# A change to a kernel

A Trainium2 kernel in Tile for eight cores. Each change is traced through the code before it is run; then its result is given, and at the end why.

## The inputs

From the reference program:

~~~python
kernel_name = 'mk_seq_postln_d1_jaxref_r8_38d937'
~~~

The reference program's inputs, by name, type and shape, before any split over the cores:

~~~text
L0_attn_u: bfloat16 [4, 1024, 128]
L0_attn_W_in: bfloat16 [256, 128]
L0_attn_log_lambda: bfloat16 [256]
L0_attn_W_out: bfloat16 [128, 256]
L0_attn_D: bfloat16 [128]
L0_ffn_ln1_w: bfloat16 [128]
L0_ffn_ln2_w: bfloat16 [128]
L0_ffn_Wq: bfloat16 [128, 128]
L0_ffn_bq: bfloat16 [128]
L0_ffn_Wk: bfloat16 [128, 32]
L0_ffn_bk: bfloat16 [32]
L0_ffn_Wv: bfloat16 [128, 32]
L0_ffn_bv: bfloat16 [32]
L0_ffn_qn_w: bfloat16 [8]
L0_ffn_kn_w: bfloat16 [8]
L0_ffn_Wg: bfloat16 [8, 8]
L0_ffn_bg: bfloat16 [8]
L0_ffn_Wo: bfloat16 [128, 128]
L0_ffn_bo: bfloat16 [128]
L0_ffn_Wr: bfloat16 [128, 8]
L0_ffn_br: bfloat16 [8]
L0_ffn_W1: bfloat16 [8, 128, 512]
L0_ffn_b1: bfloat16 [8, 512]
L0_ffn_W2: bfloat16 [8, 256, 128]
L0_ffn_b2: bfloat16 [8, 128]
~~~

## The kernel

This version passes the check below.

~~~python
import numpy as np
import ml_dtypes
import concourse.bass as bass
from concourse import mybir
BF = mybir.dt.bfloat16
F32 = mybir.dt.float32
I32 = mybir.dt.int32
ACTF = mybir.ActivationFunctionType
ALU = mybir.AluOpType
P = 128
NEG = -1.0e30
LIM = 60.0
LIM_BITS = int(np.float32((LIM / 8.0 ** 0.5) ** 0.5).view(np.int32))
def input_shard_spec():
    return {"L0_attn_u": (("core_a", "core_b"), None, None)}
def _tables():
    inv_freq = 1.0 / 10000.0 ** (np.arange(0, 8, 2, dtype=np.float64) / 8.0)
    rope = np.zeros((2, P, 4, 2, 3, 8), np.float32)
    p = np.arange(P)
    for par in range(2):
        for c in range(4):
            toks = [128 * (2 * c + p // 64) + 64 * par + p % 64]
            for b in range(2):
                half = np.where(p < 64, par, 1 - par)
                toks.append(128 * (2 * c + b) + 64 * half + p % 64)
            for h in range(3):
                f = toks[h][:, None] * inv_freq[None, :]
                rope[par, :, c, 0, h, :] = np.concatenate([np.cos(f), np.cos(f)], 1)
                rope[par, :, c, 1, h, :] = np.concatenate([-np.sin(f), np.sin(f)], 1)
    kmask = np.zeros((2, P, 1), np.float32)
    kmask[0, 64:] = 1.0
    bdmask = (p[:, None] // 8 == p[None, :] // 8).astype(np.float32)
    rep = (np.arange(8)[:, None] == p[None, :] % 8).astype(np.float32)
    return rope, kmask, bdmask, rep
def kernel(tc, ins, outs):
    nc = tc.nc
    bf = ml_dtypes.bfloat16
    rope_np, kmask_np, bd_np, rep_np = _tables()
    rk_np = np.concatenate([rope_np.reshape(2, P, 192), kmask_np], 2)
    rope_d = nc.inline_tensor(rk_np.astype(bf), "rope_c")
    bd_d = nc.inline_tensor(bd_np.astype(bf), "bd_c")
    rep_d = nc.inline_tensor(rep_np.astype(bf), "rep_c")
    u, W_in, ll, W_out, D = (ins["L0_attn_" + n] for n in ("u", "W_in", "log_lambda", "W_out", "D"))
    (ln1_w, ln2_w, Wq, bq, Wk, bk, Wv, bv, qn_w, kn_w, Wg, bg, Wo, bo, Wr, br, W1, b1, W2, b2) = (
        ins["L0_ffn_" + n]
        for n in "ln1_w ln2_w Wq bq Wk bk Wv bv qn_w kn_w Wg bg Wo bo Wr br W1 b1 W2 b2".split()
    )
    out = outs[0]
    E_ = mybir.EngineType
    V, S, G, T = nc.vector, nc.scalar, nc.gpsimd, nc.tensor
    def col(ap):
        return ap[:].unsqueeze(1)
    def row(ap, n=P):
        return ap[:].partition_broadcast(n)
    with (
        tc.sbuf_pool(name="const", bufs=1) as cp,
        tc.sbuf_pool(name="work", bufs=2) as wp,
        tc.sbuf_pool(name="pt", bufs=4) as pp,
        tc.psum_pool(name="ps_s", bufs=2) as ps_s,
        tc.psum_pool(name="ps_a", bufs=1) as ps_a,
        tc.psum_pool(name="ps_m", bufs=3) as ps_m,
    ):
        def mm(o, l, r, start=True, stop=True, **k):
            return T.matmul(o, l, r, start=start, stop=stop, skip_group_check=True, **k)
        def psm(shape, dt=F32):
            return ps_m.tile(shape, dt, name="psm", tag="psm")
        def ct(shape, dt, name):
            return cp.tile(shape, dt, name=name)
        u_nat = ct([P, 8, P], BF, "u_nat")
        uv = u[0].rearrange("(b p) d -> p b d", p=P)
        win_nat = ct([P, 2, P], BF, "win_nat")
        wout_nat = ct([P, P, 2], BF, "wout_nat")
        llt = ct([P, 2], BF, "llt")
        Dt = ct([P, 1], BF, "Dt")
        l1 = ct([P, 2], BF, "l1")
        wqkv_n = ct([P, 192], BF, "wqkv_n")
        bqkv = ct([P, 192], BF, "bqkv")
        wqk = ct([P, 2, 8], BF, "wqk")
        rk = ct([P, 193], BF, "rk")
        sm8 = ct([8, 12], BF, "sm8")
        eyeb = ct([P, P], BF, "eyeb")
        eye = ct([P, P], F32, "eye")
        onec = ct([P, 1], BF, "onec")
        epsc = ct([P, 3], F32, "epsc")
        qpd = ct([P, 4, 4, 128], BF, "qpd")
        kpd = ct([P, 8, 128], BF, "kpd")
        vaug = ct([P, 8, 4, 9], BF, "vaug")
        lam = ct([P, 2], F32, "lam")
        oml = ct([P, 2], F32, "oml")
        el = ct([P, 2], F32, "el")
        winT = ct([P, 256], BF, "winT")
        uT = ct([P, 4, 2, 2, 64], BF, "uT")
        xs = [ct([P, 4, 2, 2, 64], BF, f"xs{h}") for h in range(2)]
        KT = ct([P, 8, 4, P], BF, "KT")
        Q4 = ct([P, 4, 4, P], BF, "Q4")
        x1b = ct([P, 4, P], F32, "x1b")
        x1s = ct([P, 4, P], F32, "x1s")
        rope = ct([P, 4, 2, 24, 8], BF, "rope")
        w8 = ct([P, 8], F32, "w8")
        woc = ct([P, 2, P], BF, "woc")
        wot = ct([P, 2, P], F32, "wot")
        wom = ct([P, 2], F32, "wom")
        Df = ct([P, 2], F32, "Df")
        dc = ct([P, P], BF, "dc")
        l1f = ct([P, 2], F32, "l1f")
        wqkv = ct([P, 192], BF, "wqkv")
        rep = ct([8, P], BF, "rep")
        bdm = ct([P, P], BF, "bdm")
        bo_b = ct([P, P], BF, "bo_b")
        wo_n = ct([P, P], BF, "wo_n")
        wr_n = ct([P, 8], BF, "wr_n")
        br_b = ct([P, 8], BF, "br_b")
        w1 = ct([P, 8, 512], BF, "w1")
        w2 = ct([P, 8, 2, P], BF, "w2")
        b1p = ct([16, 512], BF, "b1p")
        b2p = ct([16, P], BF, "b2p")
        one1 = ct([P, 1], F32, "one1")
        wmax = ct([1, 1], F32, "wmax")
        tri = ct([P, 2, P], F32, "tri")
        smax = ct([P, 4, 16], F32, "smax")
        wz = ct([P, 512], BF, "wz")
        wgr = ct([8, 16, 8], BF, "wgr")
        wgbd = ct([P, P], BF, "wgbd")
        bgn = ct([P, 1], F32, "bgn")
        wrf = ct([P, 8], F32, "wrf")
        gather = [ct([P, 8, P], BF, f"gather{c}") for c in range(4)]
        mine = [ct([P, P], BF, f"mine{c}") for c in range(4)]
        rkv = rk[:, 0:192].rearrange("p (c t h d) -> p c t h d", c=4, t=2, h=3)
        kpv = kpd[:].rearrange("p b (g r) -> p b g r", g=4)
        qpv = qpd[:].rearrange("p c j (g r) -> p c (j g) r", g=4)
        spar = nc.gpsimd.partition_id() % 2
        tpar = nc.tensor.partition_id() % 2
        tpar = nc.tensor.snap(tpar)
        toth = nc.tensor.snap(1 - tpar)
        def half(t, c, sel):
            return t[:, c, :, bass.ds(sel, 1), :]
        def loads():
            D_ = nc.sync.dma_start
            D_(out=u_nat[:, 0:2, :], in_=uv[:, 0:2, :])
            nc.scalar.dma_start(out=wqk[:, 1, :], in_=row(kn_w))
            D_(out=wqk[:, 0, :], in_=row(qn_w))
            nc.scalar.dma_start(out=llt[:], in_=ll[:].rearrange("(p h) -> p h", h=2))
            D_(out=win_nat[:], in_=W_in[:, :].rearrange("(p h) d -> p h d", h=2))
            S.preload_act_table_set("natural_log_exp_and_others")
            D_(out=wout_nat[:], in_=W_out[:, :].rearrange("d (p h) -> d p h", h=2))
            nc.gpsimd.dma_start(
                out=rk[:], in_=rope_d[bass.ds(spar, 1), :, :].rearrange("o p a -> (o p) a"),
            )
            G.memset(qpd[:, 2:4], 0.0)
            D_(out=Dt[:], in_=col(D))
            D_(out=u_nat[:, 2:4, :], in_=uv[:, 2:4, :])
            D_(out=wqkv_n[:, 0:128], in_=Wq[:, :])
            D_(out=wqkv_n[:, 128:160], in_=Wk[:, :])
            D_(out=wqkv_n[:, 160:192], in_=Wv[:, :])
            D_(out=l1[:, 0:1], in_=col(ln1_w))
            D_(out=u_nat[:, 4:6, :], in_=uv[:, 4:6, :])
            D_(out=bqkv[:, 0:128], in_=row(bq))
            D_(out=bqkv[:, 128:160], in_=row(bk))
            D_(out=bqkv[:, 160:192], in_=row(bv))
            D_(out=u_nat[:, 6:8, :], in_=uv[:, 6:8, :])
            D_(out=sm8[:, 2:3], in_=col(bg))
            D_(out=sm8[:, 3:11], in_=Wg[:, :])
            D_(out=rep[:], in_=rep_d[:, :])
            D_(out=bdm[:], in_=bd_d[:, :])
            D_(out=l1[:, 1:2], in_=col(ln2_w))
            D_(out=bo_b[:], in_=row(bo))
            D_(out=wo_n[:], in_=Wo[:, :])
            D_(out=wr_n[:], in_=Wr[:, :])
            D_(out=br_b[:], in_=row(br))
            D_(out=w1[:], in_=W1[:, :, :].rearrange("e d f -> d e f"))
            D_(out=w2[:], in_=W2[:, :, :].rearrange("e (h f) d -> f e h d", h=2))
            D_(out=b1p[0:8, :], in_=b1[:, :])
            D_(out=b2p[8:16, :], in_=b2[:, :])
        def expand_rope(c):
            for t in range(2):
                wr_ = wp.tile([P, 1, 8], F32, name="wr_")
                G.tensor_tensor(wr_[:, 0, :], rkv[:, c, t, 0, :], w8[:], ALU.mult)
                G.tensor_copy(rope[:, c, t, 0:16, :], wr_[:].to_broadcast([P, 16, 8]))
            for t in range(2):
                G.tensor_copy(
                    rope[:, c, t, 16:24, :].rearrange("p (b g) d -> p b g d", b=2),
                    rkv[:, c, t, 1:3, :].unsqueeze(2).to_broadcast([P, 2, 4, 8]),
                )
        heads = {}
        def head_in(c):
            pt = psm([P, 1024], BF)
            for b in range(2):
                T.transpose(pt[:, 128 * b : 128 * b + 128], u_nat[:, 2 * c + b, :], eyeb[:])
            S.activation(uT[:, c].rearrange("p a b c -> p (a b c)"), pt[:, 0:256], ACTF.Copy)
        def head_proj(c):
            heads[c] = ps_s.tile([P, 2, 512], F32, name="hd", tag="sps")
            up = heads[c][:, 1, :].rearrange("p (h t) -> p h t", h=2)
            for h in range(2):
                mm(up[:, h, :], winT[:, 128 * h : 128 * h + 128], uT[:, c].rearrange("p a b c -> p (a b c)"))
        def scan(c, h):
            up = heads[c][:, 1, :].rearrange("p (h t) -> p h t", h=2)
            init = 0.0 if c == 0 else xs[h][:, c - 1, 1, 1, 63:64]
            V.tensor_tensor_scan(
                xs[h][:, c].rearrange("p a b c -> p (a b c)"),
                lam[:, h : h + 1].to_broadcast([P, 256]),
                up[:, h, :], init, ALU.mult, ALU.add,
            )
        def prep(c, lite=False):
            yield 1
            zc = psm([P, 512])
            zcv = zc[:, 0:256].rearrange("p (b s i) -> p b s i", b=2, s=2)
            sels = ((0, tpar), (1, toth))
            for s_, sel in sels:
                mm(zcv[:, :, s_, :], dc[:], half(uT, c, sel), start=(s_ == 0), stop=False)
                mm(zcv[:, :, s_, :], eyeb[:], half(uT, c, sel), start=False, stop=False)
            for h in range(2):
                for s_, sel in sels:
                    mm(zcv[:, :, s_, :], woc[:, h, :], half(xs[h], c, sel), start=False, stop=(h == 1))
            yield 1
            z32 = wp.tile([P, 2, 2, 64], F32, name="z32")
            zv = z32[:].rearrange("p a b c -> p (a b c)")
            if c < 2:
                S.activation(zv, zc[:, 0:256], ACTF.Copy)
            else:
                V.tensor_copy(zv, zc[:, 0:256])
            yield 0
            zof = wp.tile([P, 2, 64], F32, name="zof")
            zcb = wp.tile([P, 3, 2, 64], BF, name="zcb")
            zcv2 = zcb[:].rearrange("p k b i -> p k (b i)")
            zsq = wp.tile([P, 3, 2, 64], BF, name="zsq")
            zsv = zsq[:].rearrange("p k b i -> p k (b i)")
            V.tensor_copy(zcb[:, 0:2].rearrange("p k b i -> p (k b i)"), zv)
            if c < 2:
                S.activation(zsq[:, 0:2].rearrange("p k b i -> p (k b i)"), zv, ACTF.Square)
            else:
                V.tensor_tensor(zsq[:, 0:2].rearrange("p k b i -> p (k b i)"), zv, zv, ALU.mult)
            V.tensor_copy(zcb[:, 2], zcb[:, 0:2, 0, :])
            G.tensor_copy(zof[:], z32[:, :, 0, :])
            yield 1
            G.tensor_copy(zsq[:, 2], zsq[:, 0:2, 0, :])
            qk = zc
            st = zc[:, 256:259]
            zo = zc[:, 260:388]
            for b in range(2):
                mm(st[:, b : b + 1], zsv[:, b], onec[:])
            for b in range(2):
                o = qk[:, 128:256].rearrange("p (t b n) -> p b t n", t=2, b=2)[:, b]
                mm(o, zcv2[:, b], wqkv[:, 128:192].rearrange("p (t n) -> p t n", t=2))
            mm(qk[:, 0:128], zcv2[:, 2], wqkv[:, 0:128])
            mm(st[:, 2:3], zsv[:, 2], onec[:])
            yield 1
            vv = wp.tile([P, 4], F32, name="vv")
            S.activation(vv[:, 0:3], st, ACTF.Ln, scale=1.0 + 1e-6, bias=epsc[:, 0:1])
            av = wp.tile([P, 4], F32, name="av")
            S.activation(av[:, 0:3], vv[:, 0:3], ACTF.Exp, scale=-0.5)
            S.activation(vv[:, 3:4], st[:, 2:3], ACTF.Ln, bias=epsc[:, 1:2])
            S.activation(av[:, 3:4], vv[:, 3:4], ACTF.Exp, scale=-0.5)
            yield 0
            X = wp.tile([P, 192], BF, name="X")
            V.scalar_tensor_tensor(X[:, 0:128], qk[:, 0:128], av[:, 2:3], bqkv[:, 0:128], ALU.mult, ALU.add)
            for b in range(2):
                V.scalar_tensor_tensor(
                    X[:, 128 + 32 * b : 160 + 32 * b], qk[:, 128 + 32 * b : 160 + 32 * b], av[:, b : b + 1],
                    bqkv[:, 128:160], ALU.mult, ALU.add,
                )
            sq = wp.tile([P, 192], BF, name="sq")
            V.tensor_tensor(sq[:], X[:], X[:], ALU.mult)
            t1 = wp.tile([P, 192], BF, name="t1")
            V.tensor_tensor(t1[:], X[:], rope[:, c, 0].rearrange("p h d -> p (h d)"), ALU.mult)
            ss = wp.tile([P, 24], F32, name="ss")
            V.tensor_reduce(ss[:], sq[:].rearrange("p (h d) -> p h d", d=8), mybir.AxisListType.X, ALU.add)
            for b in range(2):
                V.scalar_tensor_tensor(
                    vaug[:, 2 * c + b, :, 0:8],
                    qk[:, 192 + 32 * b : 224 + 32 * b].rearrange("p (g d) -> p g d", d=8), av[:, b : b + 1],
                    bqkv[:, 160:192].rearrange("p (g d) -> p g d", d=8), ALU.mult, ALU.add,
                )
            yield 1
            if not lite:
                T.transpose(zo, zof[:].rearrange("p b i -> p (b i)"), eye[:])
            yield 1
            S.activation(ss[:], ss[:], ACTF.Ln, scale=1.0 / 8, bias=epsc[:, 2:3])
            rr = wp.tile([P, 24], F32, name="rr")
            S.activation(rr[:], ss[:], ACTF.Exp, scale=-0.5)
            t2 = wp.tile([P, 192], BF, name="t2")
            t2v = t2[:].rearrange("p (h a d) -> p h a d", a=2, d=4)
            Xv = X[:].rearrange("p (h a d) -> p h a d", a=2, d=4)
            rv = rope[:, c, 1].rearrange("p h (a d) -> p h a d", a=2)
            for a in range(2):
                V.tensor_tensor(t2v[:, :, a, :], Xv[:, :, 1 - a, :], rv[:, :, a, :], ALU.mult)
            V.tensor_tensor(t1[:], t1[:], t2[:], ALU.add)
            yield 0
            V.tensor_tensor(
                kpv[:, 2 * c : 2 * c + 2, :, 0:8],
                t1[:, 128:192].rearrange("p (b g d) -> p b g d", b=2, d=8),
                rr[:, 16:24].rearrange("p (b g) -> p b g", b=2).unsqueeze(3).to_broadcast([P, 2, 4, 8]),
                ALU.mult,
            )
            V.tensor_tensor(
                qpd[:, c].rearrange("p j (g r) -> p j g r", g=4)[:, :, :, 0:8],
                t1[:, 0:128].rearrange("p (g j d) -> p j g d", j=4, d=8),
                rr[:, 0:16].rearrange("p (g j) -> p j g", j=4).unsqueeze(3).to_broadcast([P, 4, 4, 8]),
                ALU.mult,
            )
            if not lite:
                V.tensor_scalar(x1s[:, c, :], zo, av[:, 3:4], None, ALU.mult)
            yield 1
            tk = psm([P, 1024], BF)
            tq = psm([P, 1024], BF)[:] if c == 0 else tk[:, 256:768]
            for b in range(2):
                T.transpose(tk[:, 128 * b : 128 * b + 128], kpd[:, 2 * c + b, :], eyeb[:])
            for j in range(4):
                T.transpose(tq[:, 128 * j : 128 * j + 128], qpd[:, c, j, :], eyeb[:])
            yield 1
            for g in range(4):
                r = slice(32 * g, 32 * g + 32)
                V.tensor_copy(KT[r, 2 * c : 2 * c + 2, g, :], tk[r, 0:256].rearrange("p (b k) -> p b k", b=2))
            if c == 0:
                S.activation(Q4[:, c].rearrange("p j q -> p (j q)"), tq[:, 0:512], ACTF.Copy)
            else:
                V.tensor_copy(Q4[:, c].rearrange("p j q -> p (j q)"), tq[:, 0:512])
            yield 1
        units = [(c, kb, gp) for c in range(4) for kb in range(2 * c + 2) for gp in range(2)]
        accs, prs, Os, spss = {}, {}, {}, {}
        def score(i):
            c, kb, gp = units[i]
            q0 = 64 if kb == 2 * c + 1 else 0
            sps = spss[i] = ps_s.tile([P, 2, 4, P], F32, name="sps", tag="sps")
            for gi in range(2):
                mm(sps[:, gi, :, q0:128], KT[:, kb, 2 * gp + gi, :], Q4[:, c, :, q0:128])
        def score_bound():
            V.tensor_reduce(wmax[:], wqk[0:1].rearrange("p a b -> p (a b)"), mybir.AxisListType.X, ALU.max,
                            apply_absolute_value=True)
        def big_scores():
            v = nc.values_load(wmax[:].bitcast(I32), engines=[E_.PE, E_.Activation, E_.DVE, E_.Pool])
            return v > LIM_BITS
        def row_max(c):
            for j in range(4):
                for b in range(c + 1):
                    t = ps_s.tile([P, 2, 4, P], F32, name="smx", tag="sps")
                    for k in range(2):
                        mm(t[:, k], Q4[:, c, j, :], KT[:, 2 * b + k, :, :])
                    if b == c:
                        V.tensor_tensor(t[:], t[:], tri[:].unsqueeze(2).to_broadcast([P, 2, 4, P]), ALU.add)
                    V.tensor_reduce(
                        smax[:, b, 4 * j : 4 * j + 4], t[:].rearrange("p b g k -> p g b k"), mybir.AxisListType.XY, ALU.max,
                    )
            V.tensor_reduce(
                qpv[:, c, :, 8], smax[:, 0 : c + 1, :].rearrange("p b h -> p h b"), mybir.AxisListType.X, ALU.max, negate=True,
            )
        def expo(i):
            c, kb, gp = units[i]
            q0 = 64 if kb == 2 * c + 1 else 0
            sps = spss.pop(i)
            pr = prs[i] = pp.tile([P, 2, 4, P], BF, name="pr")
            S.activation(
                pr[:].rearrange("p a j q -> p (a j) q")[:, :, q0:128],
                sps[:].rearrange("p a j q -> p (a j) q")[:, :, q0:128],
                ACTF.Exp,
            )
            if kb >= 2 * c:
                dq = pr[0:64].rearrange("p a j q -> p (a j) q")[:, :, q0 : q0 + 64]
                G.affine_select(
                    dq, dq, pattern=[[0, 8], [1, 64]], compare_op=ALU.is_ge, fill=0.0, base=0,
                    channel_multiplier=-1,
                )
        def weigh(i):
            c, kb, gp = units[i]
            q0 = 64 if kb == 2 * c + 1 else 0
            pr = prs.pop(i)
            if c not in accs:
                accs[c] = ps_a.tile([P, 16, 9], F32, name="acc", tag="acc")
            acc = accs[c]
            last = kb == 2 * c + 1
            for gi in range(2):
                g = 2 * gp + gi
                for j in range(4):
                    mm(
                        acc[q0:128, 4 * g + j, :], pr[:, gi, j, q0:128], vaug[:, kb, g, :],
                        start=(kb == 0 and g == 0 and j == 0), stop=last,
                    )
            if last and gp == 1:
                rden = wp.tile([P, 16], F32, name="rden")
                V.reciprocal(rden[:], acc[:, :, 8])
                O = Os[c] = wp.tile([P, 16, 8], BF, name="O")
                V.tensor_tensor(O[:], acc[:, :, 0:8], rden[:].unsqueeze(2).to_broadcast([P, 16, 8]), ALU.mult)
        def post(c):
            O = Os.pop(c)
            tail = c == 3
            yield 1
            pa = psm([P, 512])
            oT_ = pa[:, 0:64].bitcast(BF)
            T.transpose(oT_, O[:].rearrange("p h d -> p (h d)"), eyeb[:])
            G.tensor_tensor(x1b[:, c, :], x1s[:, c, :], bo_b[:], ALU.add)
            yield 1
            OT = wp.tile([P, P], BF, name="OT")
            V.tensor_copy(OT[:], oT_)
            yield 1
            gp_ = pa[:, 128:256]
            mm(gp_, wgbd[:], OT[:])
            xT = psm([P, 512])[:, 0:128] if tail else pa[:, 0:128]
            if tail:
                mm(xT, x1b[:, c, :], eye[:], start=True, stop=False)
            yield 1
            tg = wp.tile([P, P], F32, name="tg")
            S.activation(tg[:], gp_, ACTF.Exp, bias=bgn[:], scale=-1.0)
            S.activation(tg[:], tg[:], ACTF.Ln, bias=1.0)
            S.activation(tg[:], tg[:], ACTF.Exp, scale=-1.0)
            og = wp.tile([P, P], BF, name="og")
            V.tensor_tensor(og[:], tg[:], OT[:], ALU.mult)
            yield 1
            if not tail:
                mm(xT, x1b[:, c, :], eye[:], start=True, stop=False)
            mm(xT, wo_n[:], og[:], start=False, stop=True)
            ao = pa[:, 256:384]
            mm(ao, og[:], wo_n[:])
            yield 1
            xTf = wp.tile([P, P], F32, name="xTf")
            S.activation(xTf[:], xT, ACTF.Copy)
            x2 = wp.tile([P, P], F32, name="x2")
            V.tensor_tensor(x2[:], ao, x1b[:, c, :], ALU.add)
            junk = wp.tile([P, P], F32, name="junk")
            ms = wp.tile([P, 1], F32, name="ms")
            V.tensor_tensor_reduce(
                out=junk[:], in0=x2[:], in1=x2[:], op0=ALU.mult, op1=ALU.add, scale=1.0 / P, scalar=1e-6,
                accum_out=ms[:],
            )
            xTb = wp.tile([P, P], BF, name="xTb")
            V.tensor_scalar(xTb[:], xTf[:], l1f[:, 1:2], None, ALU.mult)
            yield 1
            lg = pa[:, 384:392]
            mm(lg, xTf[:], wrf[:])
            r2 = wp.tile([P, 1], F32, name="r2")
            lm = wp.tile([P, 1], F32, name="lm")
            s2 = wp.tile([P, 1], F32, name="s2")
            S.activation(lm[:], ms[:], ACTF.Ln)
            S.activation(r2[:], lm[:], ACTF.Exp, scale=-0.5)
            S.activation(s2[:], lm[:], ACTF.Exp, scale=0.5)
            x12 = wp.tile([P, P], F32, name="x12")
            G.tensor_tensor(x12[:], x1s[:, c, :], x2[:], ALU.add)
            yield 1
            lgs = wp.tile([P, 8], F32, name="lgs")
            V.scalar_tensor_tensor(lgs[:], lg, r2[:], br_b[:], ALU.mult, ALU.add)
            mx = wp.tile([P, 1], F32, name="mx")
            V.tensor_reduce(mx[:], lgs[:], mybir.AxisListType.X, ALU.max)
            eq = wp.tile([P, 8], F32, name="eq")
            V.tensor_scalar(eq[:], lgs[:], mx[:], None, ALU.is_ge)
            cnt = wp.tile([P, 8], F32, name="cnt")
            V.tensor_tensor_scan(cnt[:], one1[:].to_broadcast([P, 8]), eq[:], 0.0, ALU.mult, ALU.add)
            oh = wp.tile([P, 16], BF, name="oh")
            V.scalar_tensor_tensor(oh[:, 0:8], cnt[:], 1.0, eq[:], ALU.is_equal, ALU.mult)
            V.tensor_scalar(oh[:, 8:16], oh[:, 0:8], r2[:], None, ALU.mult)
            yield 1
            mk = wp.tile([P, 8, P], BF, name="mk")
            hm = wp.tile([P, 8, P], BF, name="hm")
            if tail:
                mbs = ps_s.tile([P, 2, 4, P], F32, name="mbs", tag="sps")
                mb = [mbs[:, 0], mbs[:, 1]]
            else:
                mb = [None, None]
            def mask(i):
                if not tail:
                    t = psm([P, 4, P])
                    mb[i] = t[:]
                for e in range(4):
                    k = 8 + 4 * i + e
                    mm(mb[i][:, e, :], oh[:, k : k + 1].to_broadcast([P, P]), eyeb[:])
            def mask_out(i):
                if i == 0:
                    S.activation(mk[:, 4 * i : 4 * i + 4, :], mb[i], ACTF.Copy)
                else:
                    V.tensor_copy(mk[:, 4 * i : 4 * i + 4, :], mb[i])
            def mask_in(i):
                V.tensor_tensor(
                    hm[:, 4 * i : 4 * i + 4, :], mk[:, 4 * i : 4 * i + 4, :],
                    xTb[:].unsqueeze(1).to_broadcast([P, 4, P]), ALU.mult,
                )
            if not tail:
                yield 1
                yield 1
            oT = pa[:, 400:464].bitcast(BF)
            T.transpose(oT[0:16, :], oh[:], eyeb[:])
            mask(0)
            yield 1
            mask_out(0)
            ohT = wp.tile([16, P], BF, name="ohT")
            V.tensor_copy(ohT[:], oT[0:16, :])
            mask_in(0)
            yield 1
            mask(1)
            yield 1
            mask_out(1)
            mask_in(1)
            yield 1
            uu = psm([P, 4, P])
            def up_(e):
                for f in range(4):
                    mm(uu[:, f, :], w1[:, e, 128 * f : 128 * f + 128], hm[:, e, :],
                       start=(e == 0 and f == 0), stop=False)
            for e in range(3):
                up_(e)
            yield 1
            yield 1
            for e in range(3, 6):
                up_(e)
            yield 1
            yield 1
            for e in range(6, 8):
                up_(e)
            for f in (2, 3, 0, 1):
                mm(uu[:, f, :], b1p[:, 128 * f : 128 * f + 128], ohT[:], start=False, stop=True)
            yy = pa[:, 0:128]
            mm(yy, ohT[:], b2p[:], start=True, stop=False)
            yield 1
            tt = wp.tile([P, 2, P], F32, name="tt")
            S.activation(tt[:], uu[:, 2:4, :], ACTF.Exp, scale=-1.0)
            S.activation(tt[:], tt[:], ACTF.Ln, bias=1.0)
            S.activation(tt[:], tt[:], ACTF.Exp, scale=-1.0)
            act = wp.tile([P, 2, P], BF, name="act")
            V.tensor_tensor(act[:], tt[:], uu[:, 0:2, :], ALU.mult)
            yield 1
            am = wp.tile([P, 2, 8, P], BF, name="am")
            for h in range(2):
                yield 1
                V.tensor_tensor(
                    am[:, h], mk[:], act[:, h, :].unsqueeze(1).to_broadcast([P, 8, P]), ALU.mult
                )
                yield 1
                for e in range(8):
                    mm(yy, am[:, h, e, :], w2[:, e, h, :], start=False, stop=(h == 1 and e == 7))
            yield 1
            z2 = wp.tile([P, P], F32, name="z2")
            V.scalar_tensor_tensor(z2[:], yy, s2[:], x12[:], ALU.mult, ALU.add)
            bs = wp.tile([P, 6], F32, name="bs")
            V.bn_stats(bs[:], z2[:])
            mv = wp.tile([P, 2], F32, name="mv")
            V.bn_aggr(mv[:], bs[:])
            yield 1
            rf = wp.tile([P, 1], F32, name="rf")
            S.activation(rf[:], mv[:, 1:2], ACTF.Ln, bias=epsc[:, 1:2])
            S.activation(rf[:], rf[:], ACTF.Exp, scale=-0.5)
            yield 1
            V.tensor_scalar(mine[c][:], z2[:], mv[:, 0:1], rf[:], ALU.subtract, ALU.mult)
            send(c)
        ov = out[:, :, :].rearrange("b (c h s i) d -> c h i b s d", c=4, h=2, s=2)
        def send(c):
            with tc.collective(replica_groups=[list(range(8))], shared_outs=[gather[c][:]], sems=1) as cc:
                (recv,) = cc.sems
                inc = cc.remote_dma_broadcast_einops(gather[c][:], mine[c][:], remote_sem=recv, repeat="R p f -> S p R f")
                cc.wait_inc(recv, inc, acquire=[gather[c][:]])
            for h in range(2):
                for s_ in range(2):
                    (nc.sync, nc.scalar if c == 3 else nc.sync)[s_].dma_start(
                        out=ov[c, h, :, :, s_, :],
                        in_=gather[c][64 * h : 64 * h + 64].rearrange("p (b s) d -> p b s d", s=2)[:, :, s_, :],
                    )
        def late_weights():
            pt = psm([P, 512])
            V.tensor_copy(wgr[:], sm8[:, 3:11].unsqueeze(1).to_broadcast([8, 16, 8]))
            mm(pt[:, 0:128], rep[:], wgr[:].rearrange("p a b -> p (a b)"))
            mm(pt[:, 128:129], rep[:], sm8[:, 2:3])
            V.tensor_tensor(wgbd[:], pt[:, 0:128], bdm[:], ALU.mult)
            V.tensor_scalar(bgn[:], pt[:, 128:129], -1.0, None, ALU.mult)
            V.tensor_copy(l1f[:, 1:2], l1[:, 1:2])
            V.tensor_scalar(wrf[:], wr_n[:], l1f[:, 1:2], None, ALU.mult)
        def warm(k):
            t = psm([P, 512])
            for _ in range(k):
                mm(t[:], eyeb[:], wz[:])
        def step(g, n=1):
            for _ in range(n):
                next(g, None)
        def advance(g):
            while next(g, 1) == 0:
                pass
        def first():
            pt = psm([P, 1024], BF)
            for h in range(2):
                T.transpose(pt[:, 128 * h : 128 * h + 128], win_nat[:, h, :], eyeb[:])
            V.tensor_copy(winT[:], pt[:, 0:256])
            S.activation(el[:], llt[:], ACTF.Exp, scale=-1.0)
            V.tensor_scalar_add(el[:], el[:], 1.0)
            V.reciprocal(lam[:], el[:])
            V.tensor_scalar(oml[:], lam[:], -1.0, 1.0, ALU.mult, ALU.add)
            head_proj(0)
            pt = psm([P, 1024], BF)
            for h in range(2):
                T.transpose(pt[:, 128 * h : 128 * h + 128], wout_nat[:, :, h], eyeb[:])
            for h in range(2):
                S.activation(wot[:, h, :], pt[:, 128 * h : 128 * h + 128], ACTF.Copy, scale=oml[:, h : h + 1],
                             accum_out=wom[:, h : h + 1])
            scan(0, 0)
            V.tensor_copy(Df[:, 0:1], Dt[:])
            V.tensor_scalar(Df[:, 1:2], Dt[:], 1.0 / P, 1.0 / P, ALU.mult, ALU.add)
            V.tensor_scalar(dc[:], eye[:], Df[:, 0:1], Df[:, 1:2], ALU.mult, ALU.subtract)
            scan(0, 1)
            V.tensor_scalar(wom[:], wom[:], 1.0 / P, None, ALU.mult)
            for h in range(2):
                V.tensor_scalar(woc[:, h, :], wot[:, h, :], wom[:, h : h + 1], None, ALU.subtract)
        def masks():
            for c in range(4):
                for h in range(2):
                    G.memset(qpv[64 * h : 64 * h + 64, c, :, 9 + 2 * c + h], NEG)
            G.memset(kpv[:, :, :, 8], 1.0)
            for b in range(8):
                G.tensor_copy(kpv[:, b, :, 9 + b], rk[:, 192:193].to_broadcast([P, 4]))
            G.memset(vaug[:, :, :, 8], 1.0)
        def w8_():
            G.tensor_tensor(w8[:], wqk[:, 0, :], wqk[:, 1, :], ALU.mult)
            G.tensor_scalar(w8[:], w8[:], 8.0 ** -0.5, None, ALU.mult)
        def wqkv_():
            V.tensor_copy(l1f[:, 0:1], l1[:, 0:1])
            V.tensor_scalar(wqkv[:], wqkv_n[:], l1f[:, 0:1], None, ALU.mult)
        def take_max():
            first()
            masks()
            w8_()
            wqkv_()
            G.memset(KT[:], 0.0)
            G.memset(tri[:], 0.0)
            G.affine_select(tri[:, 0, 0:64], tri[:, 0, 0:64], pattern=[[-1, 64]], compare_op=ALU.is_ge, fill=NEG,
                            base=0, channel_multiplier=1)
            G.affine_select(tri[:, 1, 0:64], tri[:, 1, 0:64], pattern=[[-1, 64]], compare_op=ALU.is_ge, fill=NEG,
                            base=-64, channel_multiplier=1)
            G.memset(tri[0:64, 1, 64:128], NEG)
            for c in range(4):
                if c:
                    head_in(c)
                    head_proj(c)
                    for h in range(2):
                        scan(c, h)
                expand_rope(c)
                for _ in prep(c, lite=True):
                    pass
                row_max(c)
        with tc.manual_schedule(engines={E_.PE, E_.Activation, E_.DVE, E_.Pool}):
            W = (2, 1, 2, 2, 2)
            V.memset(eyeb[:], 0.0)
            G.affine_select(eyeb[:], eyeb[:], pattern=[[-1, P]], compare_op=ALU.not_equal, fill=1.0, base=0,
                            channel_multiplier=1)
            V.memset(onec[:], 1.0 / P)
            for k, e in enumerate((1e-11, 1e-5, 1e-6)):
                V.memset(epsc[:, k : k + 1], e)
            V.memset(one1[:], 1.0)
            V.memset(wz[:], 0.0)
            V.memset(b1p[:], 0.0)
            V.memset(b2p[:], 0.0)
            loads()
            V.tensor_copy(eye[:], eyeb[:])
            V.memset(kpd[:], 0.0)
            V.memset(qpd[:, 0:2], 0.0)
            score_bound()
            head_in(0)
            big = big_scores()
            with tc.If(big):
                take_max()
            first()
            head_in(1)
            warm(W[0])
            head_proj(1)
            warm(W[1])
            masks()
            w8_()
            expand_rope(0)
            pr_ = [prep(c) for c in range(4)]
            step(pr_[0])
            step(pr_[1])
            step(pr_[0])
            wqkv_()
            scan(1, 0)
            step(pr_[0])
            step(pr_[0])
            V.memset(KT[:, 0:4], 0.0)
            head_in(2)
            warm(W[2])
            head_proj(2)
            step(pr_[0])
            expand_rope(1)
            scan(1, 1)
            step(pr_[0])
            step(pr_[1])
            step(pr_[0])
            step(pr_[1])
            step(pr_[0])
            step(pr_[1])
            step(pr_[0])
            step(pr_[1])
            step(pr_[0])
            scan(2, 0)
            warm(W[3])
            head_in(3)
            head_proj(3)
            step(pr_[1])
            step(pr_[0])
            scan(2, 1)
            step(pr_[0])
            scan(3, 0)
            scan(3, 1)
            G.memset(KT[:, 4:8], 0.0)
            expand_rope(2)
            expand_rope(3)
            n = len(units)
            gens = [(0, pr_[1]), (2, pr_[2]), (11, pr_[3])]
            starts = {0: 0, 1: 0, 2: 0}
            warm(W[4])
            score(0)
            for i in range(n):
                c = units[i][0]
                if i == 4:
                    late_weights()
                live = [g for t, g in gens if i >= t]
                for g in live:
                    advance(g)
                expo(i)
                if i + 1 < n:
                    if units[i + 1][0] != c:
                        step(pr_[c + 1], 20)
                    score(i + 1)
                if i >= 2:
                    weigh(i - 2)
                    k = units[i - 2][0]
                    if k != units[i - 1][0]:
                        gens.append((i + (2 if k == 1 else 1), post(k)))
                for g in live:
                    advance(g)
            weigh(n - 2)
            weigh(n - 1)
            for t, g in gens:
                step(g, 60)
            step(post(3), 60)
~~~

## The check

Each version is built for the chip and then run in the instruction-level simulator with its race detector on. The run must end, and the outputs must be finite and agree with the reference within bounds. A version can fail by a data race, a semaphore race, a deadlock, NaN or inf, wrong values, a read of memory that it has not written, or a refusal by the build. The simulator fills memory that was never written with NaN and refuses most reads of bytes that still belong to an earlier tile. Tile gives a tile its slot at its first write; tiles of one tag take their slots in the order in which the code first writes them, while other ready work may be reordered; a deadlock over slots is found when the kernel is built.

## Change 1, to the kernel above

~~~diff
--- before.py
+++ after.py
@@ -188,12 +188,12 @@
                 T.transpose(pt[:, 128 * b : 128 * b + 128], u_nat[:, 2 * c + b, :], eyeb[:])
             S.activation(uT[:, c].rearrange("p a b c -> p (a b c)"), pt[:, 0:256], ACTF.Copy)
         def head_proj(c):
-            heads[c] = ps_s.tile([P, 2, 512], F32, name="hd", tag="sps")
-            up = heads[c][:, 1, :].rearrange("p (h t) -> p h t", h=2)
+            heads[c] = psm([P, 2, 256]) if c > 1 else ps_s.tile([P, 2, 256], F32, name="hd", tag="sps")
+            up = heads[c]
             for h in range(2):
                 mm(up[:, h, :], winT[:, 128 * h : 128 * h + 128], uT[:, c].rearrange("p a b c -> p (a b c)"))
         def scan(c, h):
-            up = heads[c][:, 1, :].rearrange("p (h t) -> p h t", h=2)
+            up = heads[c]
             init = 0.0 if c == 0 else xs[h][:, c - 1, 1, 1, 63:64]
             V.tensor_tensor_scan(
                 xs[h][:, c].rearrange("p a b c -> p (a b c)"),
@@ -297,11 +297,9 @@
                 rr[:, 0:16].rearrange("p (g j) -> p j g", j=4).unsqueeze(3).to_broadcast([P, 4, 4, 8]),
                 ALU.mult,
             )
-            if not lite:
-                V.tensor_scalar(x1s[:, c, :], zo, av[:, 3:4], None, ALU.mult)
             yield 1
             tk = psm([P, 1024], BF)
-            tq = psm([P, 1024], BF)[:] if c == 0 else tk[:, 256:768]
+            tq = ps_s.tile([P, 2, 512], F32, name="tq", tag="sps")[:, 0, :].bitcast(BF) if c == 0 else tk[:, 256:768]
             for b in range(2):
                 T.transpose(tk[:, 128 * b : 128 * b + 128], kpd[:, 2 * c + b, :], eyeb[:])
             for j in range(4):
@@ -314,6 +312,8 @@
                 S.activation(Q4[:, c].rearrange("p j q -> p (j q)"), tq[:, 0:512], ACTF.Copy)
             else:
                 V.tensor_copy(Q4[:, c].rearrange("p j q -> p (j q)"), tq[:, 0:512])
+            if not lite:
+                V.tensor_scalar(x1s[:, c, :], zo, av[:, 3:4], None, ALU.mult)
             yield 1
         units = [(c, kb, gp) for c in range(4) for kb in range(2 * c + 2) for gp in range(2)]
         accs, prs, Os, spss = {}, {}, {}, {}
@@ -574,6 +574,9 @@
                 T.transpose(pt[:, 128 * h : 128 * h + 128], win_nat[:, h, :], eyeb[:])
             V.tensor_copy(winT[:], pt[:, 0:256])
             S.activation(el[:], llt[:], ACTF.Exp, scale=-1.0)
+            S.activation(
+                KT[:, 0:4].rearrange("p b g k -> p b (g k)"), wz[:].unsqueeze(1).to_broadcast([P, 4, 512]), ACTF.Copy,
+            )
             V.tensor_scalar_add(el[:], el[:], 1.0)
             V.reciprocal(lam[:], el[:])
             V.tensor_scalar(oml[:], lam[:], -1.0, 1.0, ALU.mult, ALU.add)
@@ -611,7 +614,7 @@
             masks()
             w8_()
             wqkv_()
-            G.memset(KT[:], 0.0)
+            G.memset(KT[:, 4:8], 0.0)
             G.memset(tri[:], 0.0)
             G.affine_select(tri[:, 0, 0:64], tri[:, 0, 0:64], pattern=[[-1, 64]], compare_op=ALU.is_ge, fill=NEG,
                             base=0, channel_multiplier=1)
@@ -651,56 +654,42 @@
                 take_max()
             first()
             head_in(1)
-            warm(W[0])
+            warm(2)
             head_proj(1)
-            warm(W[1])
             masks()
             w8_()
             expand_rope(0)
             pr_ = [prep(c) for c in range(4)]
-            step(pr_[0])
-            step(pr_[1])
-            step(pr_[0])
+            p0, p1 = pr_[0], pr_[1]
+            step(p0, 2)
             wqkv_()
             scan(1, 0)
-            step(pr_[0])
-            step(pr_[0])
-            V.memset(KT[:, 0:4], 0.0)
-            head_in(2)
-            warm(W[2])
-            head_proj(2)
-            step(pr_[0])
+            step(p0, 2)
             expand_rope(1)
+            step(p0)
+            step(p0)
             scan(1, 1)
-            step(pr_[0])
-            step(pr_[1])
-            step(pr_[0])
-            step(pr_[1])
-            step(pr_[0])
-            step(pr_[1])
-            step(pr_[0])
-            step(pr_[1])
-            step(pr_[0])
-            scan(2, 0)
-            warm(W[3])
-            head_in(3)
-            head_proj(3)
-            step(pr_[1])
-            step(pr_[0])
-            scan(2, 1)
-            step(pr_[0])
-            scan(3, 0)
-            scan(3, 1)
+            step(p0)
+            step(p1, 3)
+            step(p0, 2)
+            step(p1)
+            step(p0)
+            step(p1)
+            step(p0)
+            step(p1)
+            step(p0)
             G.memset(KT[:, 4:8], 0.0)
             expand_rope(2)
             expand_rope(3)
             n = len(units)
-            gens = [(0, pr_[1]), (2, pr_[2]), (11, pr_[3])]
+            gens = [(0, p1), (3, pr_[2]), (11, pr_[3])]
             starts = {0: 0, 1: 0, 2: 0}
-            warm(W[4])
             score(0)
             for i in range(n):
                 c = units[i][0]
+                if i in (1, 5):
+                    head_in(2 + i // 5)
+                    head_proj(2 + i // 5)
                 if i == 4:
                     late_weights()
                 live = [g for t, g in gens if i >= t]
@@ -715,7 +704,9 @@
                     weigh(i - 2)
                     k = units[i - 2][0]
                     if k != units[i - 1][0]:
-                        gens.append((i + (2 if k == 1 else 1), post(k)))
+                        gens.append((i + (3, 2, 1, 1)[k], post(k)))
+                if i in (1, 2, 5, 6):
+                    scan(2 + i // 5, (i + i // 5 - 1) % 2)
                 for g in live:
                     advance(g)
             weigh(n - 2)
~~~

### Trace

1. The diff, in order.
 - `head_proj`/`scan`: the head becomes `[P, 2, 256]` F32 (2 KiB, one bank). It takes tag `psm` for c > 1 and tag `sps` for c = 0, 1.
 - `prep`: the `x1s` read of `zo` (bank of `zc`) moves from before `tk` to after the Q4 copy. For c == 0, `tq` moves from `psm` to `sps`, as a bitcast of bank 0.
 - `first`: a ScalarE Copy of `wz` zeroes `KT[:, 0:4]`. `take_max` now memsets only `KT[:, 4:8]`, and the VectorE memset of `KT[:, 0:4]` is removed.
 - Prologue: reordered, fewer warms; heads 2 and 3 leave it.
 - Loop: heads at i = 1, 5; scans at i = 1, 2, 5, 6; `prep(2)` starts at 3; post(0) delayed by 3 and post(1) by 2.

2. Space and shapes. PSUM is `sps` 2 x 4 KiB (4 banks), `acc` 1 bank, `psm` 3 banks: eight, unchanged. `up[:, h, :]` is 256 fp32 wide, matching the 256 columns of `uT[:, c]` and `xs`. Both matmuls start in one bank, but each is a complete group; the Trainium skill states that a starting matmul clears bits, not data, so half 0 survives. `[:, 0, :].bitcast(BF)` gives `[P, 1024]`; four transposes fill 512, and `tq[:, 0:512]` reads exactly those.

3. Does `KT` have zeros everywhere before its blocks land? The copy writes `[P, 4, 512]` from `wz[:].unsqueeze(1).to_broadcast([P, 4, 512])`, with equal shapes, SBUF to SBUF, on ScalarE. `V.memset(wz[:], 0.0)` precedes `loads()`. Blocks 0..3 are first filled by `V.tensor_copy(KT[r, ...])` in preps 0 and 1, both later. Blocks 4..7 get `G.memset(KT[:, 4:8], 0.0)` before the loop, and prep 2 writes them at i = 7. In `take_max`, `first()` covers 0..3 and the memset 4..7, before `row_max`. After the If, `first()` zeroes 0..3 again and preps 0 and 1 refill them. Every block has a writer.

4. Prologue by hand. prep call k runs segment k-1: s1 allocates `zc`, s4 forms qk, s5 norms, s7 transposes zo, s9 writes kpd/qpd, s10 `tk`/`tq`, s11 KT/Q4/x1s.
 - p0 calls 1-2 (`zc0`), `scan(1, 0)`, calls 3-6, `scan(1, 1)`, call 7. Then p1 calls 1-3 (`zc1`), after both scans of chunk 1.
 - p0 calls 8-9, p1 4, p0 10, p1 5, p0 11 (`tk0`, `tq`), p1 6, p0 12.
 - `psm` live at p0 call 11: zc0, zc1, tk0 = 3. No further `psm` tile begins before p0 call 12 frees zc0 and tk0.
 - `sps`: hd0 ended at `scan(0, 1)` and hd1 at `scan(1, 1)`, so `tq` has a slot; score(0) follows.
 - Rope 0 is expanded before p0 s6, rope 1 before p1 s6. `wqkv_()` precedes s4.

5. Work tiles with two buffers. `av0` now lives to s11 of p0, while p1 allocates `av1` at its call 6. That is two live, and `av2` comes only at i = 5, after p1 ended at i = 2. The other prep tiles never exceed two generators.

6. Loop, first trips.
 - i = 0: p1 s6, then s7.
 - i = 1: `head_in(2)` uses a `psm` tile freed by the uT copy; hd2 follows, then p1 s8+s9. `scan(2, 0)` is issued, then p1 s10 takes `tk1`. Live: zc1, hd2, tk1 = 3.
 - i = 2: p1 s11 frees zc1 and tk1; `scan(2, (2+0-1)%2 = 1)` frees hd2.
 - i = 3: p2 begins, and its second advance writes `zc2`, reading `xs` chunk 2, both halves scanned. score(4) reads KT 0 and Q4[1], written at i = 2.
 - i = 4: `late_weights` has zc2 plus its own tile.
 - i = 5: `head_in(3)`, hd3, with zc2. Scans are h = (5+1-1)%2 = 1, then at i = 6 h = 0: both halves, each fed by chunk 2.
 - i = 6: p2 s10 holds zc2, tk2 after hd3's last reader. i = 7: s11 frees both.

7. Middle trips: do posts overrun three `psm` slots? post(0) is appended at i = 5 and begins at 8: pa0 at i = 8, mask(0) on advance 12 (i = 13), mask(1) on advance 14 (i = 14), `uu` on advance 16 (i = 15). p3 starts at 11: zc3 at 11, s10 on the second advance of 14, s11 on the first of 15.
 - i = 13: pa0, zc3, mb0 = 3.
 - i = 14, second advance: mb0 is already evacuated; tk3 makes pa0, zc3, tk3 = 3. Then `mask(1)` wants a fourth, because `x1s` now reads zc3 at s11 rather than s9.

8. Is that fourth request a cycle? TensorE holds at mask(1) until zc3 or tk3 is released. Releasing tk3 needs the VectorE KT copies and Q4 copy of s11; releasing zc3 needs the x1s multiply. They read tk3's transposes and zo, both ahead of mask(1) on TensorE, and `av` from ScalarE's s5. VectorE's earlier queue at i = 14 (p3 s8+s9, mask_in(0)) needs only earlier results. `mask_out(1)`, which does need mask(1), comes after p3 in `live` order, at i = 15: p3 sits ahead of post(0) in `gens`. So VectorE runs s11, frees a slot, and TensorE resumes: a stall, no cycle. Tile orders first writes within the tag, and no later `psm` tile is needed for that release.

9. Later trips. i = 15: pa0, uu, then pa1 = 3 with tk3 and zc3 gone. uu ends at i = 18; post(1)'s mask(0) at i = 20 sees pa0, pa1, mb = 3. pa0 ends at i = 21, before mask(1) that trip. post(2) begins at 26 and post(1) finishes about i = 29; post(0) ended at 22, so two posts at most share the two work buffers. c = 3's tail is untouched.

10. Does x1s arrive in time, with intact data? Its readers are in post(c) from advance 2; x1s[0] is written in the prologue, x1s[3] at i = 15. Nothing writes zc after the zo transpose. Removed warms leave only unread PSUM tiles out, so no reader loses a writer.

11. `take_max`: heads 2 and 3 in `psm` are scanned before their prep; lite preps do not read zo. `tq` there uses `sps` once hd0 is finished. No excess arises.

12. Weighing: no missing writer, illegal operand or cycle was found. The riskiest access is mask(1) of post(0) at i = 14 with four `psm` tiles wanted; it is closed by p3's s11 VectorE copies, which depend only on earlier TensorE work. The forecast is that the version passes, with a residual risk of a slot deadlock at build.

Verdict before the run: it passes the check (chance of passing: 80 in 100).

### Result

The version passed the check.

## Why change 1 passed

A near version deadlocked:

~~~text
concourse.bass_interp.DeadlockException: Deadlock detected!
Tile psm_1442 (needed by I-1443, InstMatmult from kernel.py::304) is waiting for a slot of tag 'psm' (without tag= or offset=, a tile's tag is its name) of pool 'ps_m' (bufs=3); all of that tag's slots are held by psm_1178, psm_1315, psm_1406.
If the tiles on a line above must be live at the same time, raise bufs= for their tag or give some of them another tag.
Core 0, ins I-1444, InstMatmult from kernel.py::304 deadlocked waiting for instruction I-1443, InstMatmult from kernel.py::304 to start in instruction I-1444
[cut]
~~~

From that version to this one:

~~~diff
--- before.py
+++ after.py
@@ -683,5 +683,5 @@
             expand_rope(3)
             n = len(units)
-            gens = [(0, p1), (4, pr_[2]), (11, pr_[3])]
+            gens = [(0, p1), (3, pr_[2]), (11, pr_[3])]
             starts = {0: 0, 1: 0, 2: 0}
             score(0)
@@ -705,5 +705,5 @@
                     k = units[i - 2][0]
                     if k != units[i - 1][0]:
-                        gens.append((i + (2 if k == 1 else 1), post(k)))
+                        gens.append((i + (3, 2, 1, 1)[k], post(k)))
                 if i in (1, 2, 5, 6):
                     scan(2 + i // 5, (i + i // 5 - 1) % 2)
~~~

The tight place is `tk = psm([P, 1024], BF)` in prep(3). Tag `psm` has three slots, and the change makes `zc` live until the moved `V.tensor_scalar(x1s[:, c, :], zo, ...)`, one advance after `tk`. In the earlier passing kernel that read came before `tk`, so zc3 was already free.

Prep(3) starts at i = 11 and wants tk3 on the second advance of i = 14. The near version appended post(0) with i + 1, so it began at 6: `pa` at 6 and `uu` on advance 16, at i = 13. At i = 14, pa0, zc3 and uu fill the tag. The tk3 transposes stand on TensorE ahead of the remaining `up_` matmuls that must finish before uu is read and freed, and zc3 waits for `x1s` behind the copies of tk3. That is a cycle. The message fits: psm_1442 waits at `T.transpose(tk...)`, held out by psm_1178, psm_1315 and psm_1406. Counting tiles and instructions in the order written, pa0 as 1178 puts zc3 at 1315, uu at 1406 and tk3 at 1442, so the three holders are pa0, zc3 and uu.

With `gens.append((i + (3, 2, 1, 1)[k], post(k)))` post(0) begins at 8 and uu moves to i = 15, after `x1s`. At i = 14 only mask(1) finds the tag full, and it is written after tk3, so the VectorE reads of tk3 and zc3 go ahead and free slots. The rule is in the code and the message.

On a chip. No chip run of this version is shown, and a pass in the simulator leaves that open.

The trace in hindsight. The forecast was right. Steps 7 and 8 decided it: they counted pa0, zc3 and tk3 at i = 14, found mask(1) as the fourth request, and showed that its release needs only TensorE work already queued ahead of it. Recounted, post(0) reaches advance 16 (`uu`) at i = 15 and prep(3) its `x1s` read on the first advance of i = 15, as written. Step 3 has one slip that decides nothing: prep 2 writes only blocks 4 and 5 of `KT` at i = 7, and blocks 6 and 7 are written by prep 3 at i = 15. The result settles the doubt kept in step 12 about a slot deadlock at build. The trace did not ask what an earlier start of post(0) would do; the near run shows that: uu in place of mask(1), with tk3 behind it.

To carry over. When a late read lengthens a PSUM tile's life and generators share its tag, list the live tiles at each first write on every trip, and check whether the instructions that free a full slot need only work queued ahead of the waiting write, or need that write or work behind it.
